# A change to a kernel

A Trainium2 kernel in raw Bass. Each change is traced through the code before it is run; then its result is given, and at the end why.

## The inputs

From the reference program:

~~~python
kernel_name = 'mk_decoder_preln_d1_seqx_r8_7f2920'
~~~

The reference program's inputs, by name, type and shape:

~~~text
x: float32 [2, 512, 128]
ctx_1024: float32 [2, 77, 128]
mask_BxS_ff1: float32 [2, 512]
mask_BxS2_ik0: int32 [2, 77]
L0_attn_Wq: float32 [128, 128]
L0_attn_Wk: float32 [128, 128]
L0_attn_Wv: float32 [128, 128]
L0_attn_Wo: float32 [128, 128]
L0_attn_bo: float32 [128]
L0_attn_gamma: float32 [128]
L0_attn_beta: float32 [128]
L0_xattn_Ws: float32 [128, 128]
L0_xattn_W: float32 [128, 128]
L0_xattn_w: float32 [128, 1]
L0_xattn_b: float32 [1, 128]
L0_xattn_Wcw: float32 [1, 128]
L0_xattn_bcw: float32 [1]
L0_xattn_Wcb: float32 [1, 128]
L0_xattn_bcb: float32 [1]
L0_ffn_gate_w: float32 [128, 8]
L0_ffn_gate_b: float32 [8]
L0_ffn_w1: float32 [8, 128, 256]
L0_ffn_b1: float32 [8, 256]
L0_ffn_w2: float32 [8, 128, 256]
L0_ffn_b2: float32 [8, 256]
L0_ffn_wg: float32 [8, 256, 256]
L0_ffn_bg: float32 [8, 256]
L0_ffn_w3: float32 [8, 256, 128]
L0_ffn_b3: float32 [8, 128]
~~~

## The kernel

This version passes the check below. Parts that the changes do not touch are left out, as marked.

~~~python
from contextlib import ExitStack
import concourse.bass as bass
from concourse import mybir
ALU = mybir.AluOpType
ACT = mybir.ActivationFunctionType
F32 = mybir.dt.float32
F32R = mybir.dt.float32r
I32 = mybir.dt.int32
U32 = mybir.dt.uint32
BF16 = mybir.dt.bfloat16
X = mybir.AxisListType.X
P = 128
# ... lines 13 to 20 left out
SUMS = (4, 3)
LAST = 3
def decoder_layer_program(nc, x, ctx, q_mask, Wq, Wk, Wv, Wo, bo, gamma, beta, Ws, W, w, xb, Wcw, bcw,
                          Wcb, bcb, gate_w, gate_b, w1, b1, w2, b2, wg, bg, w3, b3, out):
    B, L, D = x.shape
    T = ctx.shape[1]
    E, _, FF = w1.shape
    C = L // P
    FC = FF // P
    GROUPS = -(-T // GROUP)
    FIRST = T - (GROUPS - 1) * GROUP
    Q4 = 4
    QT = -(-T // Q4)
    QW = P // Q4
    TP = Q4 * QT
    assert D == P and L == C * P and 0 < FIRST <= GROUP and T % Q4 == 1 and QT <= QW
# ... lines 37 to 41 left out
    XB, WX, WCW, WCB = range(3 * E * FC, 3 * E * FC + 4)
    NROWS = 3 * E * FC + 4
# ... lines 44 to 51 left out
    with ExitStack() as stack:
# ... lines 53 to 56 left out
        bank = [stack.enter_context(nc.psum_tensor(f"bank{i}", [P, 512], F32)) for i in range(8)]
# ... lines 58 to 70 left out
        x_sb, h0, h0bo, xbeta, qE, kE, res, nrm, h0T, qET, kET = carved(
            [(B * C, D), (B, C, D)] + 6 * [(C, D)] + 3 * [(L,)])
        hs, ys, z = carved([(B, NT, ROW), (NT, D), (2, FC, P)])
        ctx_sb = sb("ctx_sb", [T, B, D])
        mask_i = sb("mask_i", [P, B, T], I32)
        wqkvo = sb("wqkvo", [P, 4, D])
        xw = sb("xw", [P, 2, D])
# ... lines 78 to 85 left out
        expert_i = sb("expert_i", [P, E], I32)
        expert_id = sb("expert_id", [P, E])
        minus_half = sb("minus_half", [P, C])
        before_f = sb("before_f", [P, P])
        before = sb("before", [P, P], BF16)
# ... lines 91 to 96 left out
        row_i = sb("row_i", [E, 1], I32)
        row_f = sb("row_f", [E, 1])
        home = sb("home", [P, E])
        over_home = sb("over_home", [P, E])
        pad_row = sb("pad_row", [P, ROW])
        cols = sb("cols", [P, NROWS])
        ctxT = sb("ctxT", [P, B * T])
        WvT = sb("WvT", [P, P])
        WvWo = sb("WvWo", [P, P])
        txtT = sb("txtT", [P, B * T])
        txtT_xb = sb("txtT_xb", [P, T])
        cwcb = sb("cwcb", [P, 2, B, Q4, QT])
        mask_f = sb("mask_f", [P, B, Q4, QT])
        w_pad = sb("w_pad", [P, 2 * QW - 1])
        stats = sb("stats", [P, C, 6])
# ... lines 112 to 126 left out
        h1 = sb("h1", [P, B, C, D])
        h1T = sb("h1T", [P, B, L])
        FT = sb("FT", [P, B, L])
# ... lines 130 to 132 left out
        rho = sb("rho", [P, C, Q4, QT])
# ... lines 134 to 188 left out
        mask_in, attn_w_in, ctx_in, rows_in, ln_rows_in, xw_in, small_in, gate_in = (
            sem(n) for n in ("mask_in", "attn_w_in", "ctx_in", "rows_in", "ln_rows_in", "xw_in", "small_in",
# ... lines 191 to 198 left out
        sum_in = [sem(f"sum_in{i}") for i in range(SUMS[B - 1])]
        over_w_in = [[sem(f"over_w_in{b}_{k}") for k in range(OVER)] for b in range(B)]
        out_stored = sem("out_stored")
        zeroed, ident_ready, consts_ready, rstd_ready, pool_rows = (
            sem(n) for n in ("zeroed", "ident_ready", "consts_ready", "rstd_ready", "pool_rows"))
# ... lines 204 to 207 left out
        v = {n: sem("v_" + n) for n in (
            "cols", "WvT", "WvWo", "txt", "h0", "neg_kmax", "neg_qmax", "AT", "C", "h1", "added",
            "centred", "mask", "rhoT", "exp_in", "wsbs_pre", "x2", "h2", "h2T", "dtop", "probs", "used", "slot", "owner",
            "over_cols", "z", "hT", "we", "weT", "start", "match", "rows", "att", "first")}
        copied = {n: sem("copied_" + n) for n in ("h0T", "kE", "qET", "h1T", "FT")}
        a = {n: sem("a_" + n) for n in (
            "kexp", "qexp", "tanh", "att", "wsbs", "etop", "x2b", "s", "y")}
        t = {n: sem("t_" + n) for n in (
            "cols", "WvWo", "txt", "h0T", "q", "k", "kE", "qET", "AT", "C", "out", "h1T", "FT", "rhoT",
            "rho", "h2T", "gate", "rank", "hT", "up", "g", "y", "over_cols", "weT", "b3", "sum")}
        block = stack.enter_context(nc.Block())
        def text_group(g):
            b, k = divmod(g, GROUPS)
            return b, FIRST + (k - 1) * GROUP if k else 0, GROUP if k else FIRST, g % RING
        def rows_by_act(g):
            if g in (GROUPS + 10, GROUPS + 11):
                return BY_ACT + 1
            return 0 if g in (GROUPS - 4, GROUPS - 3, 2 * GROUPS - 3, 2 * GROUPS - 2) else BY_ACT
        def from_psum(g):
            return GROUPS + 11 <= g < GROUPS + 16
# ... lines 228 to 239 stand in the diff
        end_dve = {(N0 + 7, 0): [0], (N0 + 7, 2): ["max"], (N0 + 8, 2): [2, "sums"], (N0 + 9, 0): [4, "stats"],
                   (N0 + 10, 0): [5], (N0 + 10, 1): [6, 7, "used"], (N0 + 11, 0): [9, 8, "slots"],
                   (N0 + 16, 0): ["we"], (N0 + 16, 1): ["owner"], (N0 + 18, 0): [10], (N0 + 19, 0): [11]}
        def positive(value):
            return not (isinstance(value, int) and value <= 0)
        attention_banks = [bank[0:4], bank[4:7] + [bank[3]]]
        end_bank = [bank[6], bank[7]]
        x1_bank, x2_bank = bank[0:2], bank[2:4]
        hT_bank, y_bank, g_bank = bank[4], bank[5], bank[6]
        sum_bank = [end_bank[B - 1], x1_bank[0], x2_bank[0]]
        SPLIT = 3
        chain_pe = [{0: [0], 5: [6], 6: [9], 8: [11]}, {5: [7]}, {8: [12]}]
        chain_act = [{1: [1], 6: [7]}, {}, {2: [3]}]
        chain_dve = [{2: ["sums"], 3: [4], 5: [5], 6: [7, "used"], 8: ["over_cols", 11], 9: [12]},
                     {0: ["max"], 1: [2], 3: ["stats"], 5: [6], 6: [8, 9, "slots"], 7: ["we", "owner"]}]
# ... lines 255 to 258 left out
        def _(sp):
# ... lines 260 to 263 left out
            sp.dma_start(rows[XB:XB + 1, :], xb).then_inc(rows_in, 16)
# ... lines 265 to 267 left out
            for i, m in enumerate((b1, b2, bg)):
# ... lines 269 to 272 left out
            for i, m in enumerate((bo, gamma, beta)):
                sp.dma_start(ln_rows[:, i, :], m.rearrange("(o d) -> o d", o=1).broadcast_to([P, D]))\
                    .then_inc(ln_rows_in, 16)
            for i, m in enumerate((Ws, W)):
                sp.dma_start(xw[:, i, :], m).then_inc(xw_in, 16)
            for i, m in enumerate((b1, b2, bg)):
# ... lines 279 to 297 left out
            def load_slots(b):
                sp.wait_ge(scattered[b], 16 * TOPK * C)
                for i, tiles in enumerate((slice(0, SPLIT), slice(SPLIT, NT))):
# ... lines 301 to 313 left out
            def load_sums(b):
                sp.wait_ge(start_stored[b], 16)
                for i in sums_in_turn(b):
                    sp.wait_ge(combined[b][i], 16 * len(range(i, SUMMED[b], SUMS[b])))
                    sp.dma_start(sum_rows(b, i), total[b][i][0:L].rearrange("(c p) d -> p c d", p=P))\
                        .then_inc(sum_in[i] if b + 1 == B else sums_in, 16)
            def store_rows(b):
# ... lines 321 to 324 left out
                else:
                    sp.dma_start(rows_out[:, 0:HALF], start_rows[:, b, 0:HALF]).then_inc(out_stored, 16)
# ... lines 327 to 342 left out
        def _(pool):
            nc.gpsimd.memset(ident[:], 0.0).then_inc(zeroed, 1)
            nc.gpsimd.memset(minus_half[:], -0.5).then_inc(consts_ready, 1)
            nc.gpsimd.iota(expert_i[:], pattern=[[1, E]], base=0, channel_multiplier=0)\
                .then_inc(consts_ready, 1)
# ... lines 348 to 350 left out
            pool.wait_ge(consts_ready, 2)
            def rstd_of(var=var_eps, to=rstd):
                nonlocal ln
                pool.wait_ge(var_ready, ln + 1)
                nc.gpsimd.tensor_tensor(to[:], var[:], minus_half[:], ALU.pow)\
                    .then_inc(rstd_ready, 1)
                ln += 1
            def attention_rows(b):
                pool.wait_ge(ln_rows_in, 16 * 3)
                pool.wait_ge(v["h0"], C * (b + 1))
                nc.gpsimd.tensor_tensor(h0bo_of[b], h0[:, b],
                                        ln_rows[:, 0:1, :].broadcast_to([P, C, D]), ALU.add)\
                    .then_inc(pool_rows, 1)
                nc.gpsimd.tensor_tensor(xbeta_of[b], x_sb[:, b * C:(b + 1) * C, :],
                                        ln_rows[:, 2:3, :].broadcast_to([P, C, D]), ALU.add)\
                    .then_inc(pool_rows, 1)
            def route_constants():
                nc.gpsimd.memset(before_f[:], 1.0).then_inc(zeroed, 1)
                nc.gpsimd.memset(lower[:], 1.0).then_inc(zeroed, 1)
                nc.gpsimd.memset(pad_row[:], 0.0).then_inc(zeroed, 1)
                nc.gpsimd.memset(ones_b[:], 1.0).then_inc(route_ready, 1)
                nc.gpsimd.memset(used[:], 0.0).then_inc(route_ready, 1)
                nc.gpsimd.iota(full_i[:], pattern=[[P, FULL]], base=0, channel_multiplier=0)\
                    .then_inc(route_ready, 1)
                nc.gpsimd.iota(row_i[:], pattern=[[0, 1]], base=0, channel_multiplier=1)\
                    .then_inc(route_ready, 1)
                nc.gpsimd.iota(tile_i[:], pattern=[[1, OVER]], base=0, channel_multiplier=0)\
                    .then_inc(route_ready, 1)
                for b in range(B):
                    for k in range(TOPK):
                        nc.gpsimd.iota(hrow[:, b, k, :, TOK].bitcast(I32), pattern=[[P, C]], base=0,
                                       channel_multiplier=1).then_inc(route_ready, 1)
                pool.wait_ge(zeroed, 4)
                nc.gpsimd.affine_select(out=before_f[:], in_=before_f[:], compare_op=ALU.is_ge, fill=0.0,
                                        base=-1, pattern=[[1, P]], channel_multiplier=-1)\
                    .then_inc(route_ready, 1)
                nc.gpsimd.affine_select(out=lower[:], in_=lower[:], compare_op=ALU.is_ge, fill=0.0,
                                        base=-1, pattern=[[1, E], [-1, E]], channel_multiplier=0)\
                    .then_inc(route_ready, 1)
                nc.gpsimd.iota(pad_row[:, TOK:TOK + 1].bitcast(I32), pattern=[[0, 1]], base=L,
                               channel_multiplier=1).then_inc(pad_ready, 2)
# ... lines 392 to 405 left out
            def combine(b, i):
                turn, side = divmod(i, SUMS[b])
                if i == 0:
                    pool.wait_ge(start_stored[b], 16)
                pool.wait_ge(a["y"], b * NT + i + 1)
                if positive(turn):
                    pool.wait_ge(combined[b][side], 16 * turn)
                nc.gpsimd.indirect_dma_start(
                    out=total[b][side],
                    out_offset=bass.IndirectOffsetOnAxis(ap=hs[:, b, i, TOK:TOK + 1].bitcast(U32), axis=0),
                    in_=ys[:, i, :], in_offset=None, compute_op=ALU.add).then_inc(combined[b][side], 16)
# ... lines 417 to 422 stand in the diff
            nc.gpsimd.dma_start(small[:, E:E + 1], bcw.rearrange("(o e) -> o e", o=1).broadcast_to([P, 1]))\
                .then_inc(small_in, 16)
            nc.gpsimd.dma_start(small[:, E + 1:E + 2], bcb.rearrange("(o e) -> o e", o=1)
                                .broadcast_to([P, 1])).then_inc(small_in, 16)
            nc.gpsimd.dma_start(gate_sb[:], gate_w).then_inc(gate_in, 16)
            nc.gpsimd.dma_start(small[:, 0:E], gate_b.rearrange("(o e) -> o e", o=1).broadcast_to([P, E]))\
                .then_inc(gate_in, 16)
# ... lines 430 to 436 stand in the diff
            copy_rows(0)
            scatter(0)
            pool.wait_ge(t["rho"], B * GROUPS)
            nc.gpsimd.iota(token_i, pattern=[[1, L]], base=0, channel_multiplier=0).then_inc(tokens_ready, 1)
            for i in range(SUMMED[0]):
                if i == RSTD_AT:
                    rstd_of()
                if i == ROWS_AT:
                    copy_rows(1)
                if i == SCATTER_AT:
                    scatter(1)
# ... lines 448 to 451 left out
        def _(act):
            for i in (1, 0, 2, 3):
                act.dma_start(wqkvo[:, i, :], (Wq, Wk, Wv, Wo)[i]).then_inc(attn_w_in, 16)
            def attention(b, stage):
                A, Q, K, M = attention_banks[b]
                if stage == 1:
                    act.wait_ge(t["h0T"], b + 1)
                    nc.scalar.copy(h0T[:, :], A[:, :]).then_inc(copied["h0T"], 1)
                if stage == 2:
                    act.wait_ge(t["k"], b + 1)
                    act.wait_ge(v["neg_kmax"], b + 1)
                    nc.scalar.activation(kET[:, :], K[:, :], ACT.Exp, bias=neg_kmax[:, b:b + 1],
                                         accum_out=ksum[:, b:b + 1]).then_inc(a["kexp"], 1)
                if stage == "kE":
                    act.wait_ge(t["kE"], b + 1)
                    nc.scalar.copy(kE[:].rearrange("p c d -> p (c d)"), A[:, :]).then_inc(copied["kE"], 1)
                if stage == "qexp":
                    act.wait_ge(v["neg_qmax"], b + 1)
                    for c in range(C):
                        nc.scalar.activation(qE[:, c, :], Q[:, c * P:(c + 1) * P], ACT.Exp,
                                             bias=neg_qmax[:, b, c:c + 1],
                                             accum_out=qsum[:, b, c:c + 1]).then_inc(a["qexp"], 1)
                if stage == 3 and b == 0:
# ... lines 475 to 493 stand in the diff
                    last = nc.scalar.activation(ring[:, slot, i, :], FT[:, b, :], ACT.Tanh,
                                                bias=txtT[:, b * T + t0 + i:b * T + t0 + i + 1])
                for stage in end:
                    cross_end(0, stage)
                if g == B * GROUPS - 1:
                    up_part(0)
                if n > by_act:
                    act.wait_ge(v["added"], adds_done(g))
                    last = nc.scalar.activation(ring[:, slot, 0:n - by_act, :], ring[:, slot, 0:n - by_act, :],
                                                ACT.Tanh)
                last.then_inc(a["tanh"], 1)
            def cross_end(b, stage):
# ... lines 506 to 509 left out
                if stage == 3:
                    act.wait_ge(v["wsbs_pre"], b + 1)
                    nc.scalar.activation(wsbs[:, b, 0, :], wsbs_pre[:, 0, :], ACT.Tanh, bias=small[:, E:E + 1])
                    nc.scalar.activation(wsbs[:, b, 1, :], wsbs_pre[:, 1, :], ACT.Tanh,
                                         bias=small[:, E + 1:E + 2]).then_inc(a["wsbs"], 1)
# ... lines 515 to 517 left out
            def bias_col(n, row, c):
                b, i = divmod(n, NT)
                if i < E:
                    return cols[:, row * E * FC + i * FC + c:row * E * FC + i * FC + c + 1]
                return over_cols[:, b, row * FC + c, i - E:i - E + 1]
            def up_part(n):
# ... lines 524 to 529 left out
                for c in range(FC):
                    last = nc.scalar.activation(x2b[:, n % 2, c, :], x2_bank[n % 2][:, c * P:(c + 1) * P], ACT.Identity,
                                                bias=bias_col(n, 1, c))
                last.then_inc(a["x2b"], 1)
            def silu_part(n):
# ... lines 535 to 537 left out
                for c in range(FC):
                    last = nc.scalar.activation(s[:, n % 2, c, :], g_bank[:, c * P:(c + 1) * P], ACT.Silu,
                                                bias=bias_col(n, 2, c))
                last.then_inc(a["s"], 1)
            def y_part(n):
                b, i = divmod(n, NT)
                act.wait_ge(t["y"], n + 1)
                if positive(b):
                    act.wait_ge(combined[b - 1][i % SUMS[b - 1]], 16 * (i // SUMS[b - 1] + 1))
                if i < SUMMED[b]:
                    nc.scalar.activation(ys[:, i, :], y_bank[:, 0:D], ACT.Copy,
                                         scale=hs[:, b, i, PROB:PROB + 1]).then_inc(a["y"], 1)
                else:
                    nc.scalar.copy(ys[:, i, :], y_bank[:, 0:D]).then_inc(a["y"], 1)
            for stage in (1, 2, "qexp", 3):
                attention(0, stage)
            for stage in (1, 2, "kE", "qexp"):
# ... lines 555 to 561 stand in the diff
            for g in range(GROUPS, B * GROUPS):
                for stage in end_act[0].get(g, []):
                    cross_end(0, stage)
                tanh_group(g, end_act[1].get(g, []))
            for n in range(TILES + 1):
                if positive(n):
                    silu_part(n - 1)
                for stage in chain_act[0].get(n, []):
                    cross_end(1, stage)
                if n + 1 < TILES:
                    up_part(n + 1)
                if positive(n):
# ... lines 574 to 577 left out
            act.dma_start(out[B - 1].rearrange("(c p) d -> p c d", p=P)[:, HALF:C], start_rows[:, B - 1, HALF:C])\
                .then_inc(out_stored, 16)
        @block.tensor
        def _(pe):
            def transposed(out_ap, in_ap, k):
                return nc.tensor.transpose(out_ap, in_ap, ident[0:k, 0:k])
            def attention(b, stage):
                A, Q, K, M = attention_banks[b]
                if stage == 1:
                    for c in range(C):
                        pe.wait_ge(v["h0"], C * b + c + 1)
                        mm = transposed(A[:, c * P:(c + 1) * P], h0[:, b, c, :], P)
                    mm.then_inc(t["h0T"], 1)
                if stage == "kq":
                    pe.wait_ge(copied["h0T"], b + 1)
                    nc.tensor.matmul(K[:, :], wqkvo[:, 1, :], h0T[:, :], start=True, stop=True)\
# ... lines 594 to 598 left out
                if stage == "kE":
                    pe.wait_ge(a["kexp"], b + 1)
                    for c in range(C):
                        mm = transposed(A[:, c * P:(c + 1) * P], kET[:, c * P:(c + 1) * P], P)
                    mm.then_inc(t["kE"], 1)
                if stage == "qE":
                    pe.wait_ge(a["qexp"], C * (b + 1))
                    for c in range(C):
                        mm = transposed(Q[:, c * P:(c + 1) * P], qE[:, c, :], P)
                    mm.then_inc(t["qET"], 1)
                if stage == "AT":
                    pe.wait_ge(copied["kE"], b + 1)
                    for c in range(C):
                        mm = nc.tensor.matmul(K[:, 0:P], h0[:, b, c, :], kE[:, c, :],
                                              start=(c == 0), stop=(c == C - 1))
                    mm.then_inc(t["AT"], 1)
                if stage == "C":
                    pe.wait_ge(v["AT"], b + 1)
                    nc.tensor.matmul(K[:, P:2 * P], AT[:, b, :], WvWo[:], start=True, stop=True)\
                        .then_inc(t["C"], 1)
                if stage == 5:
                    pe.wait_ge(copied["qET"], b + 1)
                    pe.wait_ge(v["C"], b + 1)
                    for c in range(C):
                        mm = nc.tensor.matmul(A[:, c * P:(c + 1) * P], qET[:, c * P:(c + 1) * P],
                                              Cm[:, b, :], start=True, stop=True)
                    mm.then_inc(t["out"], 1)
                if stage == 8:
# ... lines 627 to 635 stand in the diff
                b, t0, n, slot = text_group(g)
                pe.wait_ge(a["tanh"], g + 1)
                if b and t0 == 0:
                    pe.wait_ge(v["rhoT"], b)
                for i in range(n):
                    q, row = (t0 + i) % Q4, (t0 + i) // Q4
                    mm = nc.tensor.matmul(bank[7][q * QW:(q + 1) * QW, :],
                                          w_pad[:, QW - 1 - row:2 * QW - 1 - row],
                                          ring[:, slot, i, :], start=(row == 0),
                                          stop=(t0 + i + Q4 >= T))
                mm.then_inc(t["rho"], 1)
            def cross_end(b, stage):
# ... lines 648 to 741 left out
            def keep_clock(n, free=bank[1]):
                for _ in range(n):
                    transposed(free[:, 0:P], ident[:], P)
            pe.wait_ge(ident_ready, 1)
            keep_clock(28, bank[5])
            pe.wait_ge(attn_w_in, 64)
            attention(0, 1)
            attention(0, "kq")
# ... lines 750 to 753 left out
            for b in range(B):
                mm = transposed(bank[7][:, NROWS + b * T:NROWS + (b + 1) * T], ctx_sb[:, b, :], T)
            mm.then_inc(t["cols"], 1)
            attention(0, "kE")
            pe.wait_ge(v["cols"], 1)
            nc.tensor.matmul(bank[6][:, 0:P], WvT[:], wqkvo[:, 3, :], start=True, stop=True)\
                .then_inc(t["WvWo"], 1)
            attention(0, "AT")
            attention(0, "qE")
            pe.wait_ge(v["WvWo"], 1)
            attention(0, "C")
            attention(0, 5)
            attention(1, 1)
            pe.wait_ge(xw_in, 32)
            nc.tensor.matmul(bank[7][:, 0:B * T], xw[:, 0, :], ctxT[:], start=True, stop=True)
            for i, col in enumerate((WCW, WCB)):
                mm = nc.tensor.matmul(bank[7][:, (1 + i) * B * T:(2 + i) * B * T],
                                      cols[:, col:col + 1].broadcast_to([P, P]), ctxT[:],
                                      start=True, stop=True)
            mm.then_inc(t["txt"], 1)
            keep_clock(4)
            attention(1, "kq")
            keep_clock(14)
            attention(1, "kE")
            keep_clock(6)
# ... lines 779 to 785 stand in the diff
            keep_clock(20)
            pe.wait_ge(v["txt"], 1)
            for g in range(GROUPS):
                score_group(g)
                for stage in attention_pe.get(g, []):
                    attention(1, stage)
            cross_end(0, 0)
            for g in range(GROUPS, B * GROUPS - 3):
                score_group(g)
                for stage in end_pe.get(g, []):
                    if stage == 10:
# ... lines 797 to 837 left out
        def _(dve):
            links = 0
            def link(ins):
                nonlocal links
                links += 1
                ins.then_inc(chain, 1)
                dve.wait_ge(chain, links)
            def norm_stats(src, moments=moments, var_eps=var_eps):
                for c in range(C):
                    last = nc.vector.bn_stats(stats[:, c, :], src[:, c, :])
                link(last)
                for c in range(C):
                    last = nc.vector.bn_aggr(moments[:, c, :], stats[:, c, :])
                link(last)
                nc.vector.tensor_scalar(var_eps[:], moments[:, :, 1], EPS, None, ALU.add)\
                    .then_inc(var_ready, 1)
            def norm_apply(which, src, dst, block_done=None, moments=moments, rstd=rstd):
                dve.wait_ge(rstd_ready, LN[which] + 1)
                for c in range(C):
                    last = nc.vector.tensor_scalar(dst[:, c, :], src[:, c, :], moments[:, c, 0:1],
                                                   rstd[:, c:c + 1], ALU.subtract, ALU.mult)
                    if block_done is not None:
                        last.then_inc(block_done, 1)
                return last
            def attention(b, stage):
                A, Q, K, M = attention_banks[b]
                xs = x_sb[:, b * C:(b + 1) * C]
                if stage == "stats":
# ... lines 866 to 875 left out
                if stage == "k":
                    dve.wait_ge(t["k"], b + 1)
                    nc.vector.tensor_reduce(neg_kmax[:, b:b + 1], K[:, :], X, ALU.max, negate=True)\
# ... lines 879 to 883 left out
                if stage == "kE":
                    dve.wait_ge(t["kE"], b + 1)
                    nc.vector.tensor_copy(kE[:].rearrange("p c d -> p (c d)"), A[:, :])\
                        .then_inc(copied["kE"], 1)
                if stage == "qE" and b > 0:
                    dve.wait_ge(t["qET"], b + 1)
                    nc.vector.tensor_copy(qET[:, :], Q[:, :]).then_inc(copied["qET"], 1)
# ... lines 891 to 895 left out
                if stage == "AT":
                    dve.wait_ge(t["AT"], b + 1)
                    nc.vector.tensor_copy(AT[:, b, :], K[:, 0:P]).then_inc(v["AT"], 1)
                if stage == "C":
                    dve.wait_ge(t["C"], b + 1)
                    nc.vector.tensor_scalar(Cm[:, b, :], K[:, P:2 * P], rk[:, b:b + 1], float(D) ** -0.5,
                                            ALU.mult, ALU.mult).then_inc(v["C"], 1)
                if stage == 5:
                    dve.wait_ge(t["out"], b + 1)
                    dve.wait_ge(pool_rows, 2 * (b + 1))
                    for c in range(C):
                        last = nc.vector.scalar_tensor_tensor(
                            out=res[:, c, :], in0=A[:, c * P:(c + 1) * P], scalar=rq[:, b, c:c + 1],
                            in1=h0bo_of[b][:, c, :], op0=ALU.mult, op1=ALU.add)
                    link(last)
                    norm_stats(res[:])
                    for c in range(C):
                        last = nc.vector.scalar_tensor_tensor(
                            out=nrm[:, c, :], in0=res[:, c, :], scalar=moments[:, c, 0:1],
                            in1=ln_rows[:, 1, :], op0=ALU.subtract, op1=ALU.mult)
                    last.then_inc(v["centred"], 1)
                if stage == 6:
                    dve.wait_ge(v["centred"], b + 1)
                    dve.wait_ge(rstd_ready, LN[("attn", b)] + 1)
                    for c in range(C):
                        last = nc.vector.scalar_tensor_tensor(
                            out=x1[:, b, c, :], in0=nrm[:, c, :], scalar=rstd[:, c:c + 1],
                            in1=xbeta_of[b][:, c, :], op0=ALU.mult, op1=ALU.add)
                    link(last)
                if stage == 7:
                    norm_stats(x1[:, b])
# ... lines 927 to 939 stand in the diff
                b, t0, n, slot = text_group(g)
                if g >= RING and i == 0:
                    dve.wait_ge(t["rho"], g - RING + 1)
                if from_psum(g):
                    ins = nc.vector.tensor_scalar(ring[:, slot, i, :], attention_banks[b][0][:, :],
                                                  txtT_xb[:, t0 + i:t0 + i + 1], None, ALU.add)
                else:
                    ins = nc.vector.tensor_scalar(ring[:, slot, i, :], FT[:, b, :],
                                                  txtT[:, b * T + t0 + i:b * T + t0 + i + 1], None, ALU.add)
                if i == n - rows_by_act(g) - 1:
                    ins.then_inc(v["added"], 1)
            def cross_end(b, stage):
# ... lines 952 to 955 left out
                if stage == "max":
# ... lines 957 to 959 left out
                    link(nc.vector.tensor_tensor(
                        rho[:], R[:, :].rearrange("p (c q i) -> p c q i", c=C, q=Q4)[:, :, :, 0:QT],
                        mask_f[:, b].unsqueeze(1).broadcast_to([P, C, Q4, QT]), ALU.add))
# ... lines 963 to 966 left out
                if stage == 2:
                    dve.wait_ge(a["att"], b + 1)
                    for i in range(2):
                        last = nc.vector.tensor_tensor(
                            att[:, 1 + i], att[:, 0],
                            cwcb[:, i, b].rearrange("p q i -> p (q i)").unsqueeze(1)
                            .broadcast_to([P, C, TP]), ALU.mult)
                    last.then_inc(v["att"], 1)
                if stage == "sums":
                    dve.wait_ge(v["att"], b + 1)
                    link(nc.vector.tensor_reduce(sums[:].rearrange("p k c -> p (k c)"),
                                                 att[:].rearrange("p k c t -> p (k c) t"), X, ALU.add))
                    link(nc.vector.reciprocal(rden[:], sums[:, 0, :]))
                    nc.vector.tensor_tensor(wsbs_pre[:], sums[:, 1:3, :],
                                            rden[:].unsqueeze(1).broadcast_to([P, 2, C]), ALU.mult)\
                        .then_inc(v["wsbs_pre"], 1)
                if stage == 4:
                    dve.wait_ge(a["wsbs"], b + 1)
                    for c in range(C):
                        last = nc.vector.scalar_tensor_tensor(
                            out=x2[:, b, c, :], in0=h1[:, b, c, :], scalar=wsbs[:, b, 0, c:c + 1],
                            in1=x1[:, b, c, :], op0=ALU.mult, op1=ALU.add)
                    last.then_inc(v["x2"], 1)
                if stage == "stats":
# ... lines 991 to 997 left out
                if stage == 7:
                    dve.wait_ge(t["gate"], b + 1)
                    dve.wait_ge(gate_in, 32)
                    link(nc.vector.tensor_tensor(
                        logits[:], R[:, 0:C * E].rearrange("p (c e) -> p c e", c=C),
                        small[:, 0:E].unsqueeze(1).broadcast_to([P, C, E]), ALU.add))
                    for c in range(C):
                        last = nc.vector.max(top[:, c, :], logits[:, c, :])
                    link(last)
                    nc.vector.tensor_tensor(dtop[:], top[:, :, 1], top[:, :, 0], ALU.subtract)\
                        .then_inc(v["dtop"], 1)
                if stage == "used":
                    for c in range(C):
                        last = nc.vector.max_index(top_i[:, c, :], top[:, c, :], logits[:, c, :])
                    link(last)
                    link(nc.vector.tensor_copy(top_f[:], top_i[:, :, 0:TOPK].rearrange("p c k -> p k c")))
                    link(nc.vector.tensor_tensor(
                        chosen[:], expert_id[:].unsqueeze(1).unsqueeze(1).broadcast_to([P, TOPK, C, E]),
                        top_f[:].unsqueeze(3).broadcast_to([P, TOPK, C, E]), ALU.is_equal))
                    nc.vector.tensor_tensor(used[:, 0:C, :], chosen[:, 0], chosen[:, 1], ALU.add)\
                        .then_inc(v["used"], 1)
                if stage == 8:
                    dve.wait_ge(a["etop"], b + 1)
                    link(nc.vector.tensor_scalar(esum[:], etop[:], 1.0, None, ALU.add))
                    link(nc.vector.reciprocal(hrow[:, b, 0, :, PROB], esum[:]))
                    nc.vector.tensor_tensor(hrow[:, b, 1, :, PROB], etop[:], hrow[:, b, 0, :, PROB], ALU.mult)\
                        .then_inc(v["probs"], 1)
                if stage == "we":
                    dve.wait_ge(v["probs"], b + 1)
                    link(nc.vector.tensor_tensor(
                        weighed[:], chosen[:], hrow[:, b, :, :, PROB].unsqueeze(3).broadcast_to([P, TOPK, C, E]),
                        ALU.mult))
                    nc.vector.tensor_tensor(we[:], weighed[:, 0], weighed[:, 1], ALU.add).then_inc(v["we"], 1)
                if stage == 9:
# ... lines 1032 to 1036 left out
                    link(nc.vector.tensor_reduce(tiles_e[:], tiles_k[:], X, ALU.add))
                    link(nc.vector.tensor_tensor(tiles_below[:], lower[:],
                                                 tiles_e[:].unsqueeze(1).broadcast_to([P, E, E]), ALU.mult))
                    nc.vector.tensor_reduce(first_tile[:], tiles_below[:], X, ALU.add).then_inc(v["first"], 1)
                if stage == "slots":
                    ranks = R[:, P:P + (C + 1) * E].rearrange("p (c e) -> p c e", e=E)
                    dve.wait_ge(v["first"], b + 1)
                    link(nc.vector.tensor_tensor(base[:], first_tile[:], over_home[:], ALU.add))
                    nc.vector.tensor_tensor(place[:], ranks[:, 0:C, :],
                                            home[:].unsqueeze(1).broadcast_to([P, C, E]), ALU.add)
                    link(nc.vector.scalar_tensor_tensor(
                        out=beyond[:], in0=ranks[:, 0:C, :], scalar=float(P),
                        in1=base[:].unsqueeze(1).broadcast_to([P, C, E]), op0=ALU.is_ge, op1=ALU.mult))
                    link(nc.vector.scalar_tensor_tensor(out=place[:], in0=beyond[:], scalar=float(P), in1=place[:],
                                                        op0=ALU.mult, op1=ALU.add))
                    link(nc.vector.tensor_tensor(place_k[:], chosen[:],
                                                 place[:].unsqueeze(1).broadcast_to([P, TOPK, C, E]), ALU.mult))
                    link(nc.vector.tensor_reduce(slot_f[:], place_k[:], X, ALU.add))
                    nc.vector.tensor_copy(slot[:, b], slot_f[:]).then_inc(v["slot"], 1)
                if stage == "owner":
                    link(nc.vector.tensor_tensor(last_tile[:], first_tile[:], tiles_e[:], ALU.add))
# ... lines 1058 to 1060 left out
                    link(nc.vector.tensor_reduce(owner_f[:], passed[:], X, ALU.add))
                    link(nc.vector.tensor_scalar(owner_f[:], owner_f[:], float(E - 1), None, ALU.min))
                    nc.vector.tensor_copy(owner[:, b, :], owner_f[0:1, :]).then_inc(v["owner"], 1)
                    if b == 0:
                        nc.vector.tensor_scalar(owns[:], owner_f[0:E, :], row_f[:], None, ALU.is_equal)\
                            .then_inc(v["owner"], 1)
                    else:
                        link(nc.vector.tensor_tensor(owns_all[:], expert_id[:].unsqueeze(1).broadcast_to([P, OVER, E]),
                                                     owner_f[:].unsqueeze(2).broadcast_to([P, OVER, E]), ALU.is_equal))
                if stage == "over_cols":
                    for r in range(3):
                        last = nc.vector.tensor_tensor(
                            over_parts[:, r], cols[:, r * E * FC:(r + 1) * E * FC].rearrange("p (e c) -> p c e", c=FC)
                            .unsqueeze(2).broadcast_to([P, FC, OVER, E]),
                            owns_all[:].unsqueeze(1).broadcast_to([P, FC, OVER, E]), ALU.mult)
                    link(last)
                    nc.vector.tensor_reduce(over_cols[:, b].rearrange("p r k -> p (r k)"),
                                            over_parts[:].rearrange("p r c k e -> p (r c k) e"), X, ALU.add)\
# ... lines 1079 to 1082 left out
                if stage == 12:
                    dve.wait_ge(t["b3"], b + 1)
                    for c in range(C):
                        last = nc.vector.scalar_tensor_tensor(
                            out=start_rows[:, b, c, :], in0=R[:, c * P:(c + 1) * P],
                            scalar=wsbs[:, b, 1, c:c + 1], in1=x2[:, b, c, :], op0=ALU.add, op1=ALU.add)
                    last.then_inc(v["start"], 1)
# ... lines 1090 to 1093 left out
            def match_last():
# ... lines 1095 to 1097 left out
                for j in range(LAST):
                    ins = nc.vector.tensor_scalar(match[:, j, :], token_f, last_token[:, j:j + 1],
                                                  hs[:, b, NT - LAST + j, PROB:PROB + 1], ALU.is_equal, ALU.mult)
                ins.then_inc(v["match"], 1)
            def add_sums(b):
                dve.wait_ge(sums_in, 16 * SUMS[b])
                for i in range(1, SUMS[b]):
                    ins = nc.vector.tensor_tensor(start_rows[:, b], start_rows[:, b], sum_rows(b, i), ALU.add)
                    if i + 1 < SUMS[b]:
                        link(ins)
                return ins
            def add_last_sums(b):
                first, second, late = sums_in_turn(b)
                rows_of = sum_rows(b, first)
                tile_sums = [sum_bank[j][:, :].rearrange("p (c d) -> p c d", c=C) for j in range(LAST)]
# ... lines 1113 to 1124 stand in the diff
                        .then_inc(v["rows"], 1)
            def route_constants():
                dve.wait_ge(route_ready, 7 + TOPK * B)
# ... lines 1128 to 1136 stand in the diff
                dve.wait_ge(a["x2b"], n + 1)
                if positive(n - 1):
                    dve.wait_ge(t["g"], n - 1)
                for c in range(FC):
                    b1_col = cols[:, i * FC + c:i * FC + c + 1] if i < E else over_cols[:, b, c, i - E:i - E + 1]
                    last = nc.vector.scalar_tensor_tensor(out=z[:, n % 2, c, :], in0=x1_bank[n % 2][:, c * P:(c + 1) * P],
                                                          scalar=b1_col, in1=x2b[:, n % 2, c, :],
                                                          op0=ALU.add, op1=ALU.mult)
                last.then_inc(v["z"], 1)
            def tile_hT(n):
                dve.wait_ge(t["hT"], n + 1)
# ... lines 1148 to 1160 stand in the diff
                    dve.wait_ge(t["cols"], 1)
# ... lines 1162 to 1175 stand in the diff
                        nc.vector.tensor_scalar(mask_f[:, b, :, 0:QT - 1], mask_f[:, b, :, 0:QT - 1],
# ... lines 1177 to 1184 stand in the diff
                    attention(1, "k")
                if stage == 7:
                    attention(1, "q")
                if stage == "kE":
                    dve.wait_ge(t["WvWo"], 1)
                    nc.vector.tensor_copy(WvWo[:], bank[6][:, 0:P]).then_inc(v["WvWo"], 1)
                if stage == 8:
                    attention(1, "AT")
                    attention(1, "r")
                    dve.wait_ge(v["cols"], 1)
                    nc.vector.tensor_copy(w_pad[:, QW - 1:QW], cols[:, WX:WX + 1])
                    dve.wait_ge(t["txt"], 1)
                    for b in range(B):
                        for i in range(2):
                            at = (1 + i) * B * T + b * T
                            nc.vector.tensor_copy(
                                cwcb[:, i, b, :, 0:QT - 1],
                                bank[7][:, at:at + full].rearrange("p (i q) -> p q i", q=Q4))
# ... lines 1203 to 1218 stand in the diff
                        cross_end(0, stage)
                    add_row(g, i)
            tile_hT(0)
            tile_hT(1)
            cross_end(0, 12)
            tile_z(0)
            cross_end(1, 0)
            for n in range(TILES):
                if positive(n):
                    tile_z(n)
                for stage in chain_dve[0].get(n, []):
                    cross_end(1, stage)
# ... lines 1231 to 1263 left out
~~~

## The check

Each version is built for the chip and then run in the instruction-level simulator with its race detector on. The run must end, and the outputs must be finite and agree with the reference within bounds. A version can fail by a data race, a semaphore race, a deadlock, NaN or inf, wrong values, a read of memory that it has not written, or a refusal by the build. The simulator fills memory that was never written with NaN and refuses most reads of bytes that still belong to an earlier tile.

## Change 1, to the kernel above

~~~diff
--- before.py
+++ after.py
@@ -228,12 +228,13 @@
         def sum_rows(b, i):
             return start_rows[:, b] if i == 0 else x2[:, b] if i > TOPK else hrow[:, b, i - 1, :, 0:D]
         HALF = C // 2
+        TOKEN_HALVES = (slice(0, HALF * P), slice(HALF * P, C * P))
         def sums_in_turn(b):
             return [(SUMMED[b] + k) % SUMS[b] for k in range(SUMS[b])]
         def adds_done(g):
             return g - g // GROUPS
         attention_pe = {0: [5], 11: [8], 13: [9]}
-        attention_dve = {(2, 0): ["qE"], (6, 2): [5], (9, 1): [6], (12, 1): [7], (14, 0): [8], (15, 1): ["h1T"], (18, 0): [9]}
+        attention_dve = {(2, 0): ["C", "qE"], (6, 2): [5], (9, 1): [6], (12, 1): [7], (14, 0): [8], (15, 1): ["h1T"], (18, 0): [9]}
         N0 = GROUPS
         end_pe = {N0 + 5: [6, 7], N0 + 7: [9], N0 + 14: [10], N0 + 15: [11]}
         end_act = [{N0 + 3: [1], N0 + 9: [7]}, {N0 + 4: [3]}]
@@ -417,6 +418,7 @@
             ln = 0
             nc.gpsimd.dma_start(mask_i[:], q_mask.rearrange("(o b) t -> o b t", o=1)
                                 .broadcast_to([P, B, T])).then_inc(mask_in, 16)
+            route_constants()
             rstd_of()
             rstd_of(var_in1, rstd_in1)
             attention_rows(0)
@@ -430,7 +432,6 @@
             attention_rows(1)
             rstd_of()
             rstd_of()
-            route_constants()
             rstd_of()
             rstd_of()
             rstd_of()
@@ -475,19 +476,21 @@
                     act.wait_ge(t["qET"], b + 1)
                     nc.scalar.copy(qET[:, :], Q[:, :]).then_inc(copied["qET"], 1)
                 if stage == 8 and b == 0:
-                    act.wait_ge(t["h1T"], b + 1)
-                    nc.scalar.copy(h1T[:, b, :], M[:, :]).then_inc(copied["h1T"], 1)
+                    for i, half in enumerate(TOKEN_HALVES):
+                        act.wait_ge(t["h1T"], i + 1)
+                        nc.scalar.copy(h1T[:, b, half], M[:, half]).then_inc(copied["h1T"], 1)
                 if stage == 9 and b == 0:
-                    act.wait_ge(t["FT"], b + 1)
                     act.wait_ge(v["cols"], 1)
                     act.wait_ge(small_in, 16 * 2)
-                    nc.scalar.activation(FT[:, b, :], A[:, :], ACT.Identity, bias=cols[:, XB:XB + 1])\
-                        .then_inc(copied["FT"], 1)
+                    for i, half in enumerate(TOKEN_HALVES):
+                        act.wait_ge(t["FT"], i + 1)
+                        nc.scalar.activation(FT[:, b, half], A[:, half], ACT.Identity, bias=cols[:, XB:XB + 1])\
+                            .then_inc(copied["FT"], 1)
             def tanh_group(g, end=()):
                 b, t0, n, slot = text_group(g)
                 by_act = rows_by_act(g)
                 if g == GROUPS:
-                    act.wait_ge(copied["FT"], 2)
+                    act.wait_ge(copied["FT"], 3)
                 if g >= RING:
                     act.wait_ge(t["rho"], g - RING + 1)
                 for i in range(n - by_act, n):
@@ -555,7 +558,7 @@
                 attention(1, stage)
             for stage in (8, 9):
                 attention(0, stage)
-            act.wait_ge(copied["FT"], 1)
+            act.wait_ge(copied["FT"], 2)
             act.wait_ge(v["txt"], 1)
             for g in range(GROUPS):
                 tanh_group(g)
@@ -627,9 +630,15 @@
                     for c in range(C):
                         pe.wait_ge(v["h1"], C * b + c + 1)
                         mm = transposed(M[:, c * P:(c + 1) * P], h1[:, b, c, :], P)
-                    mm.then_inc(t["h1T"], 1)
-                if stage == 9:
-                    pe.wait_ge(copied["h1T"], b + 1)
+                        if c + 1 == C or b == 0 and c + 1 == HALF:
+                            mm.then_inc(t["h1T"], 1)
+                if stage == 9 and b == 0:
+                    for i, half in enumerate(TOKEN_HALVES):
+                        pe.wait_ge(copied["h1T"], i + 1)
+                        nc.tensor.matmul(A[:, half], xw[:, 1, :], h1T[:, b, half], start=True, stop=True)\
+                            .then_inc(t["FT"], 1)
+                if stage == 9 and b > 0:
+                    pe.wait_ge(copied["h1T"], b + 2)
                     nc.tensor.matmul(A[:, :], xw[:, 1, :], h1T[:, b, :], start=True, stop=True)\
                         .then_inc(t["FT"], 1)
             def score_group(g):
@@ -779,7 +788,6 @@
             attention(1, "AT")
             keep_clock(6)
             attention(0, 8)
-            keep_clock(6)
             attention(0, 9)
             attention(1, "C")
             attention(1, "qE")
@@ -927,13 +935,13 @@
                 if stage == 8:
                     norm_apply(("x", b), x1[:, b], h1[:, b], v["h1"])
                 if stage == "h1T" and b > 0:
-                    dve.wait_ge(t["h1T"], b + 1)
+                    dve.wait_ge(t["h1T"], b + 2)
                     nc.vector.tensor_copy(h1T[:, b, :], M[:, :]).then_inc(copied["h1T"], 1)
                 if stage == 9:
                     if b > 0:
                         nc.vector.tensor_scalar(txtT_xb[:], txtT[:, b * T:(b + 1) * T], cols[:, XB:XB + 1], None, ALU.add)\
                             .then_inc(v["txt"], 1)
-                        dve.wait_ge(t["FT"], b + 1)
+                        dve.wait_ge(t["FT"], b + 2)
                         nc.vector.tensor_scalar(FT[:, b, :], A[:, :], cols[:, XB:XB + 1], None,
                                                 ALU.add).then_inc(copied["FT"], 1)
             def add_row(g, i):
@@ -1113,12 +1121,12 @@
                 dve.wait_ge(sum_in[first], 16)
                 dve.wait_ge(t["sum"], 1)
                 link(nc.vector.tensor_tensor(rows_of, rows_of, tile_sums[0], ALU.add))
-                dve.wait_ge(sum_in[second], 16)
-                link(nc.vector.tensor_tensor(rows_of, rows_of, sum_rows(b, second), ALU.add))
                 dve.wait_ge(t["sum"], 2)
                 link(nc.vector.tensor_tensor(rows_of, rows_of, tile_sums[1], ALU.add))
                 dve.wait_ge(t["sum"], 3)
                 link(nc.vector.tensor_tensor(rows_of, rows_of, tile_sums[2], ALU.add))
+                dve.wait_ge(sum_in[second], 16)
+                link(nc.vector.tensor_tensor(rows_of, rows_of, sum_rows(b, second), ALU.add))
                 dve.wait_ge(sum_in[late], 16)
                 for half in (slice(0, HALF), slice(HALF, C)):
                     nc.vector.tensor_tensor(start_rows[:, b, half], sum_rows(b, late)[:, half], rows_of[:, half], ALU.add)\
@@ -1128,9 +1136,7 @@
                 nc.vector.tensor_copy(before[:], before_f[:])
                 nc.vector.tensor_copy(full_f[:], full_i[:])
                 nc.vector.tensor_copy(tile_f[:], tile_i[:])
-                link(nc.vector.tensor_copy(row_f[:], row_i[:]))
-                nc.vector.tensor_scalar(home[:], expert_id[:], float(P), None, ALU.mult)
-                nc.vector.tensor_scalar(over_home[:], expert_id[:], -1.0, float(E - 1), ALU.mult, ALU.add)
+                nc.vector.tensor_copy(row_f[:], row_i[:])
             def tile_z(n):
                 b, i = divmod(n, NT)
                 dve.wait_ge(t["up"], 2 * n + 2)
@@ -1148,13 +1154,26 @@
                 if positive(n - 1):
                     dve.wait_ge(t["up"], 2 * (n - 1))
                 nc.vector.tensor_copy(hT[:, n % 2, :], hT_bank[:, 0:P]).then_inc(v["hT"], 1)
-            attention(0, "stats")
-            attention(0, 0)
-            attention(1, "stats")
             nc.vector.memset(w_pad[:], 0.0)
             nc.vector.memset(cwcb[:], 0.0)
             link(nc.vector.memset(mask_f[:], PAD))
+            dve.wait_ge(consts_ready, 2)
+            link(nc.vector.tensor_copy(expert_id[:], expert_i[:]))
+            nc.vector.tensor_scalar(home[:], expert_id[:], float(P), None, ALU.mult)
+            nc.vector.tensor_scalar(over_home[:], expert_id[:], -1.0, float(E - 1), ALU.mult, ALU.add)
+            attention(0, "stats")
+            route_constants()
+            attention(0, 0)
+            attention(1, "stats")
             full = (QT - 1) * Q4
+            dve.wait_ge(mask_in, 16)
+            for b in range(B):
+                nc.vector.tensor_scalar(mask_f[:, b, :, 0:QT - 1],
+                                        mask_i[:, b, 0:full].rearrange("p (i q) -> p q i", q=Q4),
+                                        -1.0, 1.0, ALU.mult, ALU.add)
+                last = nc.vector.tensor_scalar(mask_f[:, b, 0, QT - 1:QT], mask_i[:, b, full:T],
+                                               -1.0, 1.0, ALU.mult, ALU.add)
+            last.then_inc(v["mask"], 1)
             for stage in (1, "k", "q", "kE", "r", "AT", "C", 5, 6, 7, 8, 9):
                 attention(0, stage)
                 if stage == "q":
@@ -1162,14 +1181,6 @@
                     nc.vector.tensor_copy(cols[:], bank[7][:, 0:NROWS])
                     nc.vector.tensor_copy(ctxT[:], bank[7][:, NROWS:NROWS + B * T])
                     nc.vector.tensor_copy(WvT[:], bank[7][:, 256:384]).then_inc(v["cols"], 1)
-                    dve.wait_ge(mask_in, 16)
-                    for b in range(B):
-                        nc.vector.tensor_scalar(mask_f[:, b, :, 0:QT - 1],
-                                                mask_i[:, b, 0:full].rearrange("p (i q) -> p q i", q=Q4),
-                                                -1.0, 1.0, ALU.mult, ALU.add)
-                        last = nc.vector.tensor_scalar(mask_f[:, b, 0, QT - 1:QT], mask_i[:, b, full:T],
-                                                       -1.0, 1.0, ALU.mult, ALU.add)
-                    last.then_inc(v["mask"], 1)
                 if stage == "AT":
                     dve.wait_ge(v["mask"], 1)
                     for b in range(B):
@@ -1177,8 +1188,6 @@
                                                 NEG, None, ALU.mult)
                         nc.vector.tensor_scalar(mask_f[:, b, 0, QT - 1:QT], mask_f[:, b, 0, QT - 1:QT],
                                                 NEG, None, ALU.mult)
-                    dve.wait_ge(consts_ready, 2)
-                    nc.vector.tensor_copy(expert_id[:], expert_i[:])
                 if stage == "C":
                     attention(1, 0)
                 if stage == 5:
@@ -1203,16 +1212,14 @@
                             nc.vector.tensor_copy(cwcb[:, i, b, 0, QT - 1:QT],
                                                   bank[7][:, at + full:at + T])
                     nc.vector.tensor_copy(txtT[:], bank[7][:, 0:B * T]).then_inc(v["txt"], 1)
-                    route_constants()
-                    attention(1, "C")
             dve.wait_ge(v["txt"], 1)
-            dve.wait_ge(copied["FT"], 1)
+            dve.wait_ge(copied["FT"], 2)
             for g in range(1, GROUPS):
                 for i in range(GROUP - rows_by_act(g)):
                     for stage in attention_dve.get((g, i), []):
                         attention(1, stage)
                     add_row(g, i)
-            dve.wait_ge(copied["FT"], 2)
+            dve.wait_ge(copied["FT"], 3)
             for g in range(GROUPS + 1, B * GROUPS):
                 for i in range(GROUP - rows_by_act(g)):
                     for stage in end_dve.get((g, i), []):
~~~

### Trace

1. Hunks in order.
- TOKEN_HALVES added: slices 0:HALF*P and HALF*P:C*P. `attention_dve[(2, 0)]` becomes ["C", "qE"].
- Pool: `route_constants()` moves from after four `rstd_of` calls and both `attention_rows` to just after the mask DMA.
- ACT stage 8/9, b=0: h1T and FT are copied in two halves, from M and A. `copied["h1T"]` and `copied["FT"]` now rise by 2 there. Waits on FT become 2 and 3.
- PE stage 8/9: `t["h1T"]` and `t["FT"]` rise twice for b=0, once for b=1. One `keep_clock(6)` goes.
- DVE: b=1 waits become `b + 2`.
- `add_last_sums`: the `second` addition moves behind the tile sums.
- DVE `route_constants`: home and over_home leave; row_f loses its link.
- DVE prologue: expert_id, home, over_home, route_constants and the mask conversion move early; `attention(1, "C")` leaves the stage-8 block.

2. Counts for h1T. Is the precedence right? `c + 1 == C or b == 0 and c + 1 == HALF` groups as C, or (b==0 and HALF). With 512 bank columns and P=128, C=4 and HALF=2. For b=0 the increments follow c=1 and c=3, and b=1 adds one: 1, 2, 3. ACT waits 1 then 2; DVE waits `b + 2` = 3. `copied["h1T"]` is 1, 2 from ACT and 3 from DVE; PE waits 1, 2, then 3. The numbers agree.

3. Counts for FT. PE increments at each half and once for b=1: 3. ACT waits 1 and 2; DVE waits 3. `copied["FT"]` is 1, 2 from ACT and 3 from DVE. The first tanh groups wait 2, and `g == GROUPS` waits 3. Could DVE's increment stand in for ACT's? DVE first passes `dve.wait_ge(copied["FT"], 2)`, so ACT's two come first.

4. Moved stage "C" for b=1. K is `attention_banks[1][2]` = bank[6]. PE writes K[:, P:2P] after `attention(0, 9)`. Does something overwrite bank 6 before DVE reads it at (2, 0)? PE's next printed steps use bank 5 (qE), bank 1 (keep_clock), bank 7 (score) and bank 4 (stage 5), and stage 5 waits `v["C"]` >= 2. End bank 6 comes only after those groups. Could this deadlock? The same wait of stage 5 needs `copied["qET"]` 2, which DVE already gave at (2, 0); "C" stands just before it and needs only `t["C"]` = 2, issued before score_group(0). It does not add a cycle.

5. Early Pool block. `pool.wait_ge(zeroed, 4)` needs the ident memset plus three memsets inside, all Pool's own. Route increments: ones_b, used, three iotas, TOPK*B, two selects = 7 + TOPK*B, which is DVE's wait. The block does not wait on DVE, so DVE waiting for it between "stats" and stage 0 cannot lock. Whether hrow shares carved bytes with another tensor is in left-out lines.

6. DVE constants. expert_id is copied under `consts_ready` 2 (minus_half and expert_i) and linked before home and over_home read it. row_f has no link, but its reader is the "owner" stage; many later links on this strict-FIFO engine come between. full_f and tile_f are likewise covered by a later link before use; before is read by PE behind its wait on `v["used"]`. No read precedes its writer.

7. Mask. The memset of mask_f is linked, then `mask_in` 16 guards mask_i; the DMA is issued before Pool's `route_constants`. `v["mask"]` is still waited on at "AT". The code removed from the "q" and "AT" blocks carried only that mask wait and the consts wait, both moved along.

8. add_last_sums. Each addition is linked; the wait on `sum_in[second]` still precedes its read, and addition order changes only rounding.

9. PSUM banks of the half copies. For b=0, M = bank[3] and A = bank[0]. PE: `transposed(M[:, c * P:(c + 1) * P], ...)` for c=0, 1, then an increment to 1, then c=2, 3 into the same bank 3 after only `v["h1"]` 3 and 4. ACT: after `t["h1T"]` 1 it runs `nc.scalar.copy(h1T[:, b, half], M[:, half])`, reading bank 3 columns 0:256 on all partitions. Does any wait hold PE's c=2 until that copy ends? `v["h1"]` comes from DVE's norm_apply, which is independent of ACT. None does.

10. Are disjoint columns enough? The Trainium skill (PSUM) says two engines in one bank and quadrant collide whatever the bytes, a TensorE write against a ScalarE read included; colliding reads mostly return wrong data. It says to guard by bank and quadrant. All four quadrants are used on both sides here.

11. Stage 9. PE writes A[:, 0:256] of bank 0, increments `t["FT"]` to 1, waits `copied["h1T"]` 2, then writes A[:, 256:512]. ACT gives that second h1T increment and goes on to wait `t["FT"]` 1 and read A[:, 0:256]. The same increment releases PE's second write and precedes ACT's first read, so they overlap almost by design. PE's second matmul does not wait for `copied["FT"]`.

12. Does the earlier code share a bank this way? There, one increment followed all four transposes and one followed the whole FT matmul, so ACT began after PE had left the bank. The tile sums also use three separate banks (7, 0, 2). The printed parts show no unordered pair of this kind before the change.

13. Ranking: counts, lifetimes and moved constants hold. The fault is the unordered PE write and ACT read in bank 3, met first, then the same in bank 0. If only byte overlap were checked, the halves would be disjoint and the version would run. The forecast is a PSUM bank conflict, with that remaining doubt.

Verdict before the run: it fails with a data race (chance of passing: 42 in 100).

### Result

The version failed with a data race.

~~~text
PsumBankConflict: PSUM bank conflict (core 0): Activation READ(bank3) and the earlier PE WRITE(bank3) both use PSUM bank 3, partitions 0-31, and nothing orders them: the earlier instruction is PE instruction #112 and engine Activation is only synchronized with PE instructions through #111.
Prior Instruction I-1299 :  PE Matmult wait:S[v_h1]>=3 out=[dt.float32@bank3_set+256:[[512, 128], [1, 128]]] in=[dt.float32@ident_set:[[128, 128], [1, 128]], dt.float32@h1_set+256:[[1024, 128], [1, 128]]] start_tensor_calc=True stop_tensor_calc=True is_transpose=True tile_size=(128, 128) tile_position=(0, 0) 
Current Instruction I-671 : ACT TensorCopy wait:S[t_h1T]>=1 out=[dt.float32@h1T_set:[[1024, 128], [1, 256]]] in=[dt.float32@bank3_set:[[512, 128], [1, 256]]]  update:S[copied_h1T]++1
~~~

## Trying a fix

Step 9 found it: #112 is the c=2 transpose at `v_h1`>=3, released beside ACT's copy, which waits only `t_h1T`>=1 (through #111). Upper halves need another bank in stages 8 and 9; batch 0's K, bank 2, is already evacuated, whereas `keep_clock` writes bank 1.

~~~diff
--- before.py
+++ after.py
@@ -479,5 +479,5 @@
                     for i, half in enumerate(TOKEN_HALVES):
                         act.wait_ge(t["h1T"], i + 1)
-                        nc.scalar.copy(h1T[:, b, half], M[:, half]).then_inc(copied["h1T"], 1)
+                        nc.scalar.copy(h1T[:, b, half], (M, K)[i][:, half]).then_inc(copied["h1T"], 1)
                 if stage == 9 and b == 0:
                     act.wait_ge(v["cols"], 1)
@@ -485,5 +485,5 @@
                     for i, half in enumerate(TOKEN_HALVES):
                         act.wait_ge(t["FT"], i + 1)
-                        nc.scalar.activation(FT[:, b, half], A[:, half], ACT.Identity, bias=cols[:, XB:XB + 1])\
+                        nc.scalar.activation(FT[:, b, half], (A, K)[i][:, half], ACT.Identity, bias=cols[:, XB:XB + 1])\
                             .then_inc(copied["FT"], 1)
             def tanh_group(g, end=()):
@@ -630,5 +630,6 @@
                     for c in range(C):
                         pe.wait_ge(v["h1"], C * b + c + 1)
-                        mm = transposed(M[:, c * P:(c + 1) * P], h1[:, b, c, :], P)
+                        half_bank = K if b == 0 and c >= HALF else M
+                        mm = transposed(half_bank[:, c * P:(c + 1) * P], h1[:, b, c, :], P)
                         if c + 1 == C or b == 0 and c + 1 == HALF:
                             mm.then_inc(t["h1T"], 1)
@@ -636,5 +637,5 @@
                     for i, half in enumerate(TOKEN_HALVES):
                         pe.wait_ge(copied["h1T"], i + 1)
-                        nc.tensor.matmul(A[:, half], xw[:, 1, :], h1T[:, b, half], start=True, stop=True)\
+                        nc.tensor.matmul((A, K)[i][:, half], xw[:, 1, :], h1T[:, b, half], start=True, stop=True)\
                             .then_inc(t["FT"], 1)
                 if stage == 9 and b > 0:
~~~

PE fills bank 2 while ACT reads bank 3, then bank 2 while ACT reads bank 0. `v["C"]` frees bank 2 before stage 8, and `copied["h1T"]` at 2 frees it again before the second FT matmul. Later reuse follows `a["tanh"]` waits. No count changes. The remaining risks are a left-out use of bank 2 and a fault in the early Pool block, such as carved bytes shared with `hrow`, hidden until now. A pass is more likely than not. Chance of passing: 83 in 100.

The patched version passed the check.

The pass confirms that the upper halves may use bank 2 in both stages and that the hidden faults feared in the forecast, bytes shared with `hrow` included, did not show; the version was not run on a chip. The patch cures the fault: both copies stay in halves with no wait added. It gives up no overlap, only bank 2 for that while. Neither stage's edit was run alone.

## Why change 1 failed

The deciding rule, stated by the message and by the Trainium skill on PSUM, goes by bank and 32-partition quadrant, not by bytes. Before the change a single increment followed all four transposes, and another the whole FT matmul, so ACT read each bank only after PE had finished with it.

A chip would be harmed too whenever the two accesses overlap in time: the skill gives a `PSUM_COLLISION` error for this pairing even at disjoint columns, and mostly wrong data for colliding reads. That timing is not run.

The trace in hindsight. The forecast before the first run was right. Steps 9 and 10 decided it, and both hold. Step 8 says too much with "Each addition is linked": the last two half additions carry `.then_inc(v["rows"], 1)` and no link, which does not affect the result.

The message settles the doubt of step 13 whether only byte overlap is checked. Step 2 inferred C=4 from the 512-column bank; the `h1_set` row of 1024 fits B*C*D = 2*4*128. Step 5 left the carving of `hrow` open, and the later pass shows no failure from it in the simulator.

The second fault, in step 11, was not reached by the failing run. The patched version does not have it: the second matmul goes to `K` through `(A, K)[i]`, and its wait for `copied["h1T"]` 2 means ACT has finished reading `K`.

To carry over. When one PSUM result is split so that another engine starts on the first part earlier, check that PE's remaining writes go to another bank or quadrant, or wait for that read; disjoint columns of one bank do not separate them.
